# A change to a kernel

A Trainium2 kernel in raw Bass. Each change is traced through the code before it is run; then its result is given, and at the end why.

## The inputs

From the reference program:

~~~python
kernel_name = 'mk_decoder_postln_d4_seqx_r8_5c126a'
~~~

The reference program's inputs, by name, type and shape:

~~~text
x: float32 [8, 128, 128]
ctx_768: float32 [8, 77, 96]
mask_BxS_bf1: bool [8, 128]
mask_BxS2_bf1: bool [8, 77]
L0_attn_Wq: float32 [128, 128]
L0_attn_Wk: float32 [128, 128]
L0_attn_Wv: float32 [128, 128]
L0_xattn_Wq: float32 [128, 1024]
L0_xattn_Wk: float32 [96, 1024]
L0_xattn_Wv: float32 [96, 1024]
L0_xattn_Wo: float32 [1024, 128]
L0_xattn_bo: float32 [128]
L0_ffn_W1: float32 [128, 512]
L0_ffn_b1: float32 [512]
L0_ffn_A1: float32 [3, 128, 8]
L0_ffn_B1: float32 [3, 8, 512]
L0_ffn_R1: float32 [128, 3]
L0_ffn_W2: float32 [512, 128]
L0_ffn_b2: float32 [128]
L0_ffn_A2: float32 [3, 512, 8]
L0_ffn_B2: float32 [3, 8, 128]
L0_ffn_R2: float32 [512, 3]
L1_attn_qkv_w: float32 [384, 128]
L1_attn_qkv_b: float32 [384]
L1_attn_proj_w: float32 [128, 128]
L1_attn_proj_b: float32 [128]
L1_xattn_Wq: float32 [128, 1024]
L1_xattn_Wk: float32 [96, 1024]
L1_xattn_Wv: float32 [96, 1024]
L1_xattn_Wo: float32 [1024, 128]
L1_xattn_bo: float32 [128]
L1_ffn_clip_x: float32 [1]
L1_ffn_clip_down: float32 [1]
L1_ffn_w_gate: float32 [352, 128]
L1_ffn_w_up: float32 [352, 128]
L1_ffn_w_down: float32 [128, 352]
L2_attn_Wq: float32 [128, 128]
L2_attn_Wk: float32 [128, 128]
L2_attn_Wv: float32 [256, 128]
L2_attn_Wg: float32 [256, 128]
L2_attn_Wo: float32 [128, 256]
L2_attn_g_norm_w: float32 [64]
L2_xattn_Wq: float32 [128, 128]
L2_xattn_Wk: float32 [96, 128]
L2_xattn_Wv: float32 [96, 128]
L2_xattn_W_film_in: float32 [128, 256]
L2_xattn_b_film_in: float32 [256]
L2_xattn_W_film_out: float32 [128, 256]
L2_xattn_b_film_out: float32 [256]
L2_xattn_g_norm_in: float32 [128]
L2_xattn_b_norm_in: float32 [128]
L2_xattn_g_norm_out: float32 [128]
L2_xattn_b_norm_out: float32 [128]
L2_xattn_g_ffn: float32 [128]
L2_xattn_b_ffn: float32 [128]
L2_xattn_W1: float32 [128, 512]
L2_xattn_b1: float32 [512]
L2_xattn_W2: float32 [512, 128]
L2_xattn_b2: float32 [128]
L2_xattn_log_dt: float32 [128]
L2_xattn_A_re: float32 [128, 64]
L2_xattn_A_im: float32 [128, 64]
L2_xattn_C_re: float32 [128, 64]
L2_xattn_C_im: float32 [128, 64]
L2_xattn_D_skip: float32 [128]
L2_xattn_mod_gate: float32 []
L2_ffn_Wg: float32 [16, 128]
L2_ffn_We_gate: float32 [16, 64, 128]
L2_ffn_We_up: float32 [16, 64, 128]
L2_ffn_We_down: float32 [16, 128, 64]
L2_ffn_Ws_gate: float32 [256, 128]
L2_ffn_Ws_up: float32 [256, 128]
L2_ffn_Ws_down: float32 [128, 256]
L2_ffn_Wsg: float32 [1, 128]
L3_attn_wq: float32 [128, 128]
L3_attn_wk: float32 [128, 128]
L3_attn_wv: float32 [128, 128]
L3_attn_wo: float32 [128, 128]
L3_xattn_Wq: float32 [128, 512]
L3_xattn_Wk: float32 [96, 512]
L3_xattn_Wv: float32 [96, 512]
L3_xattn_Wo: float32 [512, 128]
L3_xattn_bo: float32 [128]
L3_ffn_W_r: float32 [128, 128]
L3_ffn_W_k: float32 [128, 128]
L3_ffn_W_v: float32 [128, 128]
L3_ffn_mu_r: float32 [128]
L3_ffn_mu_k: float32 [128]
~~~

## The kernel

This version passes the check below. Parts that the changes do not touch are left out, as marked.

~~~python
from contextlib import ExitStack
import concourse.bass as bass
from concourse import mybir
F32 = mybir.dt.float32
ALU = mybir.AluOpType
ACT = mybir.ActivationFunctionType
AX = mybir.AxisListType.X
B, S, D = 8, 128, 128
SK, DC = 77, 96
SLOTS = range(4)
HALVES = B // len(SLOTS)
GH = 8
DH = 64
# ... lines 14 to 33 left out
LATE = {
    "l2a_w": (128, 512), "l2a_vg": (128, 512), "l2a_wo": (128, 256), "l2a_cos": (128, 128),
    "l2a_sin": (128, 128), "l2a_decay": (128, 512), "l2a_gn": (128, 256),
# ... lines 37 to 45 left out
    "ident": (128, 128), "center": (128, 128), "mean": (128, 128),
# ... lines 47 to 53 left out
LOAD_ORDER = [
    ["cols", "l0a_w", "ident", "center", "mean", "ones_row"],
# ... lines 56 to 60 left out
    ["heads", "l2a_w", "l2a_vg", "l2a_wo", "l2a_cos", "l2a_sin", "l2a_decay", "l2a_gn"],
    ["l2x_wq", "l2x_wk", "l2x_wv", "l2x_film", "l2x_filmb", "l2x_w1", "l2x_b1", "l2x_w2"],
    ["l2f_wr", "l2f_gate", "l2f_up", "l2f_down", "l2f_sel"],
    ["l3a_w", "l3a_wv", "l3a_wo", "l3a_cos", "l3a_sin"],
    ["l3x_wq", "l3x_wk", "l3x_wv", "l3x_wo"],
    ["l3f_w"],
]
LOAD_NAMES = ["l0a", "l0x", "l0f", "l1a", "l1x", "l1f", "l2a", "l2x", "l2f", "l3a", "l3x", "l3f"]
LOAD_LAST = ["l2f", "l3a", "l3x", "l3f"]
def st_norm(p):
    return f"pe:{p}cent act:{p}sq pe:{p}var act:{p}lnv act:{p}rstd dve:{p}x".split()
def st_l0a():
    return """pe:l0a.proj act:l0a.qkv pe:l0a.logits dve:l0a.max act:l0a.exp dve:l0a.rsum dve:l0a.probs
        pe:l0a.probsT act:l0a.probsTc pe:l0a.av dve:l0a.y""".split()
def st_cross(p, heads):
# ... lines 76 to 82 stand in the diff
def st_mole():
    steps = []
    for k in "12":
        q = f"l0f.{k}."
        steps += f"""pe:{q}gz dve:{q}max act:{q}exp dve:{q}rsum dve:{q}gates dve:{q}zg pe:{q}zT act:{q}zTc
            pe:{q}base""".split()
        steps += [f"act:{q}relu"] if k == "1" else []
    return steps + ["dve:l0f.y"]
def st_flow():
    return """pe:l1a.qkv act:l1a.expqk act:l1a.lnqk act:l1a.qk dve:l1a.sumse dve:l1a.mix act:l1a.vc
        pe:l1a.in_out dve:l1a.recip dve:l1a.qr dve:l1a.kr dve:l1a.sums2e dve:l1a.mix2 pe:l1a.conserved
        dve:l1a.clip act:l1a.expsink dve:l1a.clip2 dve:l1a.srcmax act:l1a.expsrc act:l1a.lnsink act:l1a.sink
        dve:l1a.srcr dve:l1a.vcomp pe:l1a.kvT act:l1a.kvTc pe:l1a.kv dve:l1a.kvm pe:l1a.av
        dve:l1a.o pe:l1a.proj dve:l1a.y""".split()
def st_ffn_up():
    return """dve:l1f.q1 dve:l1f.q2 dve:l1f.q3 pe:l1f.gu act:l1f.silu dve:l1f.h dve:l1f.hmax""".split()
# ... lines 99 to 106 stand in the diff
    return ["pe:l2x.qk", "pe:l2x.v", "act:l2x.qc", "dve:l2x.kc", "pe:l2x.scores", "dve:l2x.vc", "dve:l2x.scaled",
            "pool:l2x.work", *top, *"""dve:l2x.nmax act:l2x.exp dve:l2x.picked dve:l2x.sum
            dve:l2x.rsum dve:l2x.rmean pool:l2x.probs dve:l2x.mean pe:l2x.meanT act:l2x.meanTc pe:l2x.ct act:l2x.ctc
            pe:l2x.film act:l2x.filmc pe:l2x.cent act:l2x.sq pe:l2x.var act:l2x.lnv act:l2x.rstd
            dve:l2x.x1 dve:l2x.modm dve:l2x.mod0 dve:l2x.mod pe:l2x.uT act:l2x.usave""".split()]
def st_film_out():
    return """dve:l2y.modm dve:l2y.mod dve:l2y.xt""".split() + st_norm("l2yn.") \
        + "dve:l2y.h pe:l2y.w1 act:l2y.gelu pe:l2y.w2 dve:l2y.t".split() + st_norm("l2ym.") \
        + ["dve:l2y.xg", "dve:l2y.y"]
def st_moe():
    steps = """pe:l2f.route dve:l2f.nmax act:l2f.exp act:l2f.expw dve:l2f.w1 dve:l2f.w dve:l2f.top dve:l2f.two
        dve:l2f.cut dve:l2f.sel dve:l2f.sum dve:l2f.rsum dve:l2f.gates pe:l2f.gT act:l2f.gTc""".split()
    for g in range(5):
        steps += [f"pe:l2f.gu{g}", f"act:l2f.silu{g}", f"dve:l2f.u{g}", f"dve:l2f.hw{g}"]
    return steps + ["pe:l2f.down", "dve:l2f.y"]
def st_l3a():
    return """pe:l3a.proj act:l3a.v dve:l3a.cos dve:l3a.sin pool:l3a.rot pe:l3a.logits dve:l3a.max dve:l3a.nmax
        act:l3a.exp dve:l3a.rsum dve:l3a.probs pe:l3a.probsT act:l3a.probsTc pe:l3a.av act:l3a.out pe:l3a.wo
# ... lines 125 to 130 left out
class Events:
# ... lines 132 to 140 left out
        self.last = {}
    def rank(self, name):
        return self.ranks[name]
    def value(self, eng, n, s):
        return (n + s // 4 * self.total[eng]) * (16 if eng == "sp" else 1)
    def after(self, name, s):
        eng, n = self.where[name]
        return self.sems[eng][s % 4], self.value(eng, n, s)
    def done(self, name, s):
        eng, n = self.where[name]
        assert self.last.get((eng, s), 0) == n - 1, f"{name} is out of order"
        self.last[eng, s] = n
        return self.sems[eng][s % 4], 16 if eng == "sp" else 1
# ... lines 154 to 157 left out
    def staggered(self, me, program, *others):
# ... lines 159 to 164 left out
        programs = [*others, *[slot(n) for n in SLOTS]]
        at = [next(q, None) for q in programs]
        while any(r is not None for r in at):
            n = min((n for n, r in enumerate(at) if r is not None), key=lambda n: (at[n], n))
            at[n] = next(programs[n], None)
class Memory:
    def __init__(self, nc, ctx):
        def sb(name, shape):
            return ctx.enter_context(nc.sbuf_tensor(name, shape, F32))
        self.w = {}
        self.early = sb("early", [128, 128 * 128])
        self.late = sb("late", [128, sum(c for _, c in LATE.values())])
        for region, sizes in ((self.early, EARLY), (self.late, LATE)):
            at = 0
            for n, (r, c) in sizes.items():
                self.w[n] = region[0:r, at:at + c]
                at += c
        self.toeplitz = self.early[:, :].rearrange("p (d t) -> p d t", d=D)
# ... lines 183 to 189 stand in the diff
        self.x = [self.x_all[:, b, :] for b in range(B)]
        self.ctx = [self.ctx_all[:, b, :] for b in range(B)]
        self.small = HALVES * [sb(f"small{s}", [128, 96]) for s in SLOTS]
        self.eps = sb("eps", [128, 4])
        self.maxima = sb("maxima", [128, 2 * B + 16])
        self.taps = sb("taps", [128, 2 * S - 1])
        self.omu = sb("omu", [128, 2])
        self.neg_bias = sb("neg_bias", [128, 2])
        self.masks = ctx.enter_context(nc.sbuf_tensor("masks", [128, B * SK + B], mybir.dt.uint8))
        self.ps = HALVES * [ctx.enter_context(nc.psum_tensor(f"ps{s}", [128, 2, 512], F32)) for s in SLOTS]
    def col(self, name):
        return self.w["cols"][:, COL[name]:COL[name] + 1]
def build(nc, dram, out, taps_dram, y_dram):
    with ExitStack() as ctx:
        M = Memory(nc, ctx)
        W = M.w
        mm, tr = nc.tensor.matmul, nc.tensor.transpose
        V = nc.vector
        G = nc.gpsimd
        ident = W["ident"]
        loaded = {n: ctx.enter_context(nc.semaphore(f"loaded_{n}")) for n in ["inputs", *LOAD_NAMES]}
# ... lines 211 to 216 stand in the diff
        y_stored = ctx.enter_context(nc.semaphore("y_stored"))
        y_back = ctx.enter_context(nc.semaphore("y_back"))
        toeplitz_loaded = ctx.enter_context(nc.semaphore("toeplitz_loaded"))
        sems = {e: [ctx.enter_context(nc.semaphore(f"{e}_done{s}")) for s in SLOTS]
                for e in ("pe", "act", "dve", "pool", "sp")}
        nums = [q.num for v in sems.values() for q in v]
        cleared = range(min(nums), max(nums) + 1)
        assert len(cleared) == len(nums)
        def A(s):
            return M.ps[s][:, 0, :]
        def Bk(s):
            return M.ps[s][:, 1, :]
        def wk(s, a, n, rows=128):
            return M.work[0:rows, s % 4, a:a + n]
# ... lines 231 to 234 left out
        def r3(ap, a):
            return ap.rearrange("p (a b) -> p a b", a=a)
        table = {"exp_ln": False}
        def act_fn(out, src, func, **kw):
            if func in (ACT.Silu, ACT.Gelu, ACT.Sin):
                table["exp_ln"] = False
            elif func in (ACT.Exp, ACT.Ln) and not table["exp_ln"]:
                nc.scalar.preload_act_table_set("natural_log_exp_and_others")
                table["exp_ln"] = True
            return nc.scalar.activation(out, src, func, **kw)
        def norm_pe(pe, E, s, p, y):
# ... lines 246 to 249 left out
            pe.wait_ge(*E.after(p + "sq", s))
            mm(A(s)[:, 128:256], W["mean"], M.sq[s][:, :], start=True, stop=True).then_inc(*E.done(p + "var", s))
        def norm_act(act, E, s, p):
            yield E.rank(p + "sq")
            act.wait_ge(*E.after(p + "cent", s))
            act_fn(M.sq[s][:, :], A(s)[:, 0:128], ACT.Square).then_inc(*E.done(p + "sq", s))
            yield E.rank(p + "lnv")
            act.wait_ge(*E.after(p + "var", s))
            act_fn(M.rstd[s][:, :], A(s)[:, 128:256], ACT.Ln, bias=M.eps[:, 0:1]).then_inc(*E.done(p + "lnv", s))
            yield E.rank(p + "rstd")
            act.wait_ge(*E.after(p + "lnv", s))
            act_fn(M.rstd[s][:, :], M.rstd[s][:, :], ACT.Exp, scale=-0.5).then_inc(*E.done(p + "rstd", s))
# ... lines 262 to 265 left out
        def l0a_pe(pe, E, s):
# ... lines 267 to 279 left out
            pe.wait_ge(*E.after("l0a.probs", s))
            tr(Bk(s)[:, 128:256], wk(s, 384, 128), ident).then_inc(*E.done("l0a.probsT", s))
# ... lines 282 to 285 left out
        def l0a_act(act, E, s):
            yield E.rank("l0a.qkv")
            act.wait_ge(*E.after("l0a.proj", s))
            act_fn(wk(s, 0, 384), A(s)[:, 0:384], ACT.Copy).then_inc(*E.done("l0a.qkv", s))
            yield E.rank("l0a.exp")
            act.wait_ge(*E.after("l0a.max", s))
            act_fn(wk(s, 384, 128), Bk(s)[:, 0:128], ACT.Exp, bias=sm(s, 0, 1), accum_out=sm(s, 1, 1))\
# ... lines 293 to 295 left out
            act_fn(wk(s, 512, 128), Bk(s)[:, 128:256], ACT.Copy).then_inc(*E.done("l0a.probsTc", s))
        def l0a_dve(dve, E, s):
            yield E.rank("l0a.max")
            dve.wait_ge(*E.after("l0a.logits", s))
            V.tensor_reduce(sm(s, 0, 1), Bk(s)[:, 0:128], AX, ALU.max, negate=True).then_inc(*E.done("l0a.max", s))
            yield E.rank("l0a.rsum")
            dve.wait_ge(*E.after("l0a.exp", s))
            V.reciprocal(sm(s, 2, 1), sm(s, 1, 1)).then_inc(*E.done("l0a.rsum", s))
            yield E.rank("l0a.probs")
            dve.wait_ge(*E.after("l0a.rsum", s))
            V.tensor_scalar(wk(s, 384, 128), wk(s, 384, 128), sm(s, 2, 1), D ** -0.5, ALU.mult, ALU.mult)\
                .then_inc(*E.done("l0a.probs", s))
# ... lines 308 to 313 stand in the diff
            for g in range(heads // GH):
                q = f"{p}.{g}."
                yield E.rank(q + "q")
                pe.wait_ge(*E.after(x, s))
                if g:
                    pe.wait_ge(*E.after(f"{p}.{g - 1}.out", s))
                for j in range(4):
                    c = (4 * g + j) * 128
                    last = mm(A(s)[:, j * 128:j * 128 + 128], W[p + "_wq"][:, c:c + 128], M.x[s][:, :],
                              start=True, stop=True)
                last.then_inc(*E.done(q + "q", s))
                yield E.rank(q + "k")
                if g:
                    pe.wait_ge(*E.after(f"{p}.{g - 1}.probsTb", s))
                for j in range(4):
                    c = (4 * g + j) * 128
                    last = mm(Bk(s)[:, j * SK:j * SK + SK], W[p + "_wk"][:, c:c + 128], M.ctx[s][:, :],
                              start=True, stop=True)
                last.then_inc(*E.done(q + "k", s))
                yield E.rank(q + "v")
                pe.wait_ge(*E.after(q + "qc", s))
                mm(A(s)[0:SK, :], M.ctx[s][:, :], W[p + "_wv"][:, g * 512:g * 512 + 512], start=True, stop=True)\
# ... lines 336 to 352 stand in the diff
                pe.wait_ge(*E.after(q + "probsTb", s))
# ... lines 354 to 367 stand in the diff
            for g in range(heads // GH):
                q = f"{p}.{g}."
# ... lines 370 to 396 stand in the diff
                yield E.rank(q + "sub")
                dve.wait_ge(*E.after(q + "max", s))
                V.tensor_tensor(probs.rearrange("p (a h k) -> p a h k", a=2, h=4), scores,
                                bc(sm(s, 0, GH).rearrange("p (a h k) -> p a h k", a=2, h=4), [128, 2, 4, SK]),
                                ALU.subtract).then_inc(*E.done(q + "sub", s))
                yield E.rank(q + "sum")
                dve.wait_ge(*E.after(q + "exp", s))
                V.tensor_reduce(sm(s, 8, GH), r3(probs, GH), AX, ALU.add).then_inc(*E.done(q + "sum", s))
                yield E.rank(q + "rsum")
                dve.wait_ge(*E.after(q + "sum", s))
# ... lines 407 to 413 stand in the diff
                                   ALU.add, ALU.add).then_inc(*E.done(p + ".y", s))
        def cross_pool(pool, E, s, p, heads):
            for g in range(heads // GH):
# ... lines 417 to 423 stand in the diff
            if s == 0:
                pe.wait_ge(loaded["l0f"], count["l0f"])
            for k, chunks, at in (("1", 1, 0), ("2", 4, 128)):
                q = f"l0f.{k}."
                gz = A(s)[:, 0:27] if k == "1" else Bk(s)[:, 128:155]
                yield E.rank(q + "gz")
                pe.wait_ge(*E.after(x if k == "1" else "l0f.1.relu", s))
                for c in range(chunks):
                    src = M.x[s][:, :] if k == "1" else wk(s, 160 + c * 128, 128)
                    last = mm(gz, src, W[f"l0f_ar{k}"][:, c * 27:c * 27 + 27], start=(c == 0), stop=(c == chunks - 1))
                last.then_inc(*E.done(q + "gz", s))
                yield E.rank(q + "zT")
                pe.wait_ge(*E.after(q + "zg", s))
                tr(Bk(s)[0:25, 256:384], wk(s, 0, 25), ident).then_inc(*E.done(q + "zT", s))
# ... lines 438 to 451 left out
        def mole_act(act, E, s):
            for k in "12":
# ... lines 454 to 457 left out
                act_fn(sm(s, 4, 3), gz[:, 24:27], ACT.Exp, bias=sm(s, 0, 1), accum_out=sm(s, 1, 1))\
# ... lines 459 to 461 left out
                act_fn(wk(s, 32, 128, 25), Bk(s)[0:25, 256:384], ACT.Copy).then_inc(*E.done(q + "zTc", s))
# ... lines 463 to 466 left out
        def mole_dve(dve, E, s, x):
            for k in "12":
# ... lines 469 to 484 left out
                V.tensor_tensor(r3(wk(s, 0, 24), 3), r3(gz[:, 0:24], 3),
# ... lines 486 to 490 left out
        def flow_pe(pe, E, s, x):
# ... lines 492 to 508 left out
            tr(A(s)[:, 0:128], wk(s, 128, 128), ident)
            tr(A(s)[:, 128:256], wk(s, 896, 128), ident).then_inc(*E.done("l1a.kvT", s))
# ... lines 511 to 519 left out
        def flow_act(act, E, s):
            yield E.rank("l1a.expqk")
            act.wait_ge(*E.after("l1a.qkv", s))
            act_fn(wk(s, 0, 128), A(s)[:, 0:128], ACT.Exp, scale=-1.0, bias=M.neg_bias[:, 0:1])
            act_fn(wk(s, 128, 128), A(s)[:, 128:256], ACT.Exp, scale=-1.0, bias=M.neg_bias[:, 1:2])\
# ... lines 525 to 527 left out
            act_fn(wk(s, 0, 256), wk(s, 0, 256), ACT.Ln, bias=M.eps[:, 1:2]).then_inc(*E.done("l1a.lnqk", s))
            yield E.rank("l1a.qk")
            act.wait_ge(*E.after("l1a.lnqk", s))
            act_fn(wk(s, 0, 128), wk(s, 0, 128), ACT.Exp, scale=-1.0, accum_out=sm(s, 0, 1))
            act_fn(wk(s, 128, 128), wk(s, 128, 128), ACT.Exp, scale=-1.0, accum_out=sm(s, 1, 1))\
                .then_inc(*E.done("l1a.qk", s))
            yield E.rank("l1a.vc")
            act_fn(wk(s, 256, 128), A(s)[:, 256:384], ACT.Identity, bias=M.col("l1a_bv")).then_inc(*E.done("l1a.vc", s))
            yield E.rank("l1a.expsink")
            act.wait_ge(*E.after("l1a.clip", s))
            act_fn(wk(s, 1024, 128), Bk(s)[:, 256:384], ACT.Exp, scale=-1.0, bias=M.eps[:, 2:3])\
# ... lines 539 to 541 left out
            act_fn(wk(s, 896, 128), wk(s, 896, 128), ACT.Exp, bias=sm(s, 8, 1), accum_out=sm(s, 9, 1))\
# ... lines 543 to 545 left out
            act_fn(wk(s, 1024, 128), wk(s, 1024, 128), ACT.Ln, bias=M.eps[:, 1:2]).then_inc(*E.done("l1a.lnsink", s))
            yield E.rank("l1a.sink")
            act.wait_ge(*E.after("l1a.lnsink", s))
            act_fn(wk(s, 1024, 128), wk(s, 1024, 128), ACT.Exp, scale=-1.0).then_inc(*E.done("l1a.sink", s))
            yield E.rank("l1a.kvTc")
            act.wait_ge(*E.after("l1a.kvT", s))
            act_fn(wk(s, 1152, 256), A(s)[:, 0:256], ACT.Copy).then_inc(*E.done("l1a.kvTc", s))
        def flow_dve(dve, E, s, x):
            yield E.rank("l1a.sumse")
            dve.wait_ge(*E.after("l1a.qk", s))
# ... lines 556 to 594 left out
            dve.wait_ge(*E.after("l1a.vc", s))
# ... lines 596 to 617 left out
        def ffn_up_act(act, E, s):
            yield E.rank("l1f.silu")
            act.wait_ge(*E.after("l1f.gu", s))
            act_fn(wk(s, 128, 384), A(s)[:, 0:384], ACT.Silu).then_inc(*E.done("l1f.silu", s))
        def ffn_up_dve(dve, E, s):
# ... lines 623 to 634 left out
            dve.wait_ge(*E.after("l1f.silu", s))
# ... lines 636 to 640 left out
        def ffn_down_pe(pe, E, s):
            yield E.rank("l1f.down")
            pe.wait_ge(*E.after("l1f.r3", s))
# ... lines 644 to 647 left out
        def ffn_down_dve(dve, E, s):
# ... lines 649 to 655 left out
            yield E.rank("l1f.r3")
            dve.wait_ge(*E.after("l1f.r2", s))
            V.tensor_scalar(wk(s, 0, 384), wk(s, 0, 384), -QMAX - 1.0, M.maxima[:, 18:19], ALU.max, ALU.mult)\
                .then_inc(*E.done("l1f.r3", s))
# ... lines 660 to 662 left out
        def ret_pe(pe, E, s, x):
            if s == 0:
                pe.wait_ge(loaded["l2a"], count["l2a"])
            yield E.rank("l2a.qk")
# ... lines 667 to 670 left out
            last.then_inc(*E.done("l2a.qk", s))
            yield E.rank("l2a.vg")
            mm(Bk(s), M.x[s][:, :], W["l2a_vg"], start=True, stop=True).then_inc(*E.done("l2a.vg", s))
            yield E.rank("l2a.scores")
            pe.wait_ge(*E.after("l2a.qheads", s))
            mm(A(s), wk(s, 640, 128), wk(s, 2560, 512), start=True, stop=True).then_inc(*E.done("l2a.scores", s))
            yield E.rank("l2a.o")
            pe.wait_ge(*E.after("l2a.decayed", s))
            pe.wait_ge(*E.after("l2a.vgc", s))
            for h in range(4):
                last = mm(Bk(s)[:, h * 64:h * 64 + 64], wk(s, 1280 + h * 128, 128), wk(s, 768 + h * 64, 64),
                          start=True, stop=True)
            last.then_inc(*E.done("l2a.o", s))
            yield E.rank("l2a.ogT")
            pe.wait_ge(*E.after("l2a.og", s))
            tr(A(s)[:, 0:128], wk(s, 2304, 128), ident)
            tr(A(s)[:, 128:256], wk(s, 2432, 128), ident).then_inc(*E.done("l2a.ogT", s))
            yield E.rank("l2a.wo")
            pe.wait_ge(*E.after("l2a.ogTc", s))
            mm(Bk(s)[:, 256:384], W["l2a_wo"][:, 0:128], wk(s, 2560, 128), start=True, stop=False)
            mm(Bk(s)[:, 256:384], W["l2a_wo"][:, 128:256], wk(s, 2688, 128), start=False, stop=True)\
                .then_inc(*E.done("l2a.wo", s))
        def ret_act(act, E, s):
# ... lines 694 to 702 stand in the diff
            yield E.rank("l2a.lnms")
            act.wait_ge(*E.after("l2a.ms", s))
            act_fn(sm(s, 4, 4), sm(s, 0, 4), ACT.Ln, scale=1.0 / 64, bias=M.eps[:, 0:1]).then_inc(*E.done("l2a.lnms", s))
            yield E.rank("l2a.rms")
            act.wait_ge(*E.after("l2a.lnms", s))
            act_fn(sm(s, 8, 4), sm(s, 4, 4), ACT.Exp, scale=-0.5).then_inc(*E.done("l2a.rms", s))
            yield E.rank("l2a.ogTc")
            act.wait_ge(*E.after("l2a.ogT", s))
            act_fn(wk(s, 2560, 256), A(s)[:, 0:256], ACT.Copy).then_inc(*E.done("l2a.ogTc", s))
        def rotate_dve(dve, E, s, p, qk, tab):
            yield E.rank(p + "cos")
            a = A(s).rearrange("p (j w n) -> p j w n", j=2, w=2)
            dve.wait_ge(*E.after(qk, s))
            V.tensor_tensor(r3(wk(s, 0, 256), 2), a[:, :, 0, :],
                            bc(W[tab + "_cos"].rearrange("p (a n) -> p a n", a=1), [128, 2, 128]), ALU.mult)\
                .then_inc(*E.done(p + "cos", s))
            yield E.rank(p + "sin")
            V.tensor_tensor(r3(wk(s, 256, 256), 2), a[:, :, 1, :],
                            bc(W[tab + "_sin"].rearrange("p (a n) -> p a n", a=1), [128, 2, 128]), ALU.mult)\
                .then_inc(*E.done(p + "sin", s))
        def rotate_pool(pool, E, s, p):
            yield E.rank(p + "rot")
            pool.wait_ge(*E.after(p + "sin", s))
            G.tensor_tensor(wk(s, 512, 256), wk(s, 0, 256), wk(s, 256, 256), ALU.add).then_inc(*E.done(p + "rot", s))
        def ret_dve(dve, E, s, x):
            if s == 0:
                dve.wait_ge(loaded["l2a"], count["l2a"])
            yield from rotate_dve(dve, E, s, "l2a.", "l2a.qk", "l2a")
            yield E.rank("l2a.decayed")
            dve.wait_ge(*E.after("l2a.scores", s))
            V.tensor_tensor(wk(s, 1280, 512), A(s), W["l2a_decay"], ALU.mult).then_inc(*E.done("l2a.decayed", s))
            yield E.rank("l2a.ms")
            dve.wait_ge(*E.after("l2a.sq", s))
            V.tensor_reduce(sm(s, 0, 4), r3(wk(s, 1792, 256), 4), AX, ALU.add).then_inc(*E.done("l2a.ms", s))
            yield E.rank("l2a.on")
            dve.wait_ge(*E.after("l2a.rms", s))
            V.tensor_tensor(r3(wk(s, 2304, 256), 4), r3(Bk(s)[:, 0:256], 4),
# ... lines 740 to 742 left out
            dve.wait_ge(*E.after("l2a.on", s))
            dve.wait_ge(*E.after("l2a.gw", s))
            V.tensor_tensor(wk(s, 2304, 256), wk(s, 2304, 256), wk(s, 2048, 256), ALU.mult).then_inc(*E.done("l2a.og", s))
            yield E.rank("l2a.y")
            dve.wait_ge(*E.after("l2a.wo", s))
            V.tensor_tensor(M.y[s][:, :], Bk(s)[:, 256:384], M.x[s][:, :], ALU.add).then_inc(*E.done("l2a.y", s))
        def ret_pool(pool, E, s):
            if s == 0:
                pool.wait_ge(loaded["l2a"], count["l2a"])
            yield from rotate_pool(pool, E, s, "l2a.")
            yield E.rank("l2a.qheads")
            pool.wait_ge(*E.after("l2a.rot", s))
# ... lines 755 to 763 stand in the diff
            yield E.rank("l2x.qk")
            pe.wait_ge(*E.after(x, s))
            mm(A(s)[:, 0:128], W["l2x_wq"], M.x[s][:, :], start=True, stop=True)
            mm(A(s)[:, 128:128 + SK], W["l2x_wk"], M.ctx[s][:, :], start=True, stop=True).then_inc(*E.done("l2x.qk", s))
            yield E.rank("l2x.v")
            mm(Bk(s)[0:SK, 0:128], M.ctx[s][:, :], W["l2x_wv"], start=True, stop=True).then_inc(*E.done("l2x.v", s))
            yield E.rank("l2x.scores")
            pe.wait_ge(*E.after("l2x.qc", s))
            pe.wait_ge(*E.after("l2x.kc", s))
            mm(A(s)[:, 0:4 * SK], wk(s, 0, 128), wk(s, 2409, 4 * SK), start=True, stop=True)\
                .then_inc(*E.done("l2x.scores", s))
            yield E.rank("l2x.meanT")
            pe.wait_ge(*E.after("l2x.mean", s))
            tr(Bk(s)[0:SK, 128:256], wk(s, 1308, SK), ident).then_inc(*E.done("l2x.meanT", s))
            yield E.rank("l2x.ct")
            pe.wait_ge(*E.after("l2x.meanTc", s))
            pe.wait_ge(*E.after("l2x.vc", s))
# ... lines 781 to 792 left out
            pe.wait_ge(*E.after("l2x.sq", s))
            mm(Bk(s)[:, 128:256], W["mean"], M.sq[s][:, :], start=True, stop=True).then_inc(*E.done("l2x.var", s))
            yield E.rank("l2x.uT")
            pe.wait_ge(*E.after("l2x.mod", s))
            tr(A(s)[:, 0:128], wk(s, 2409, 128), ident).then_inc(*E.done("l2x.uT", s))
        def film_act(act, E, s):
            yield E.rank("l2x.qc")
            act.wait_ge(*E.after("l2x.qk", s))
            act_fn(wk(s, 0, 128), A(s)[:, 0:128], ACT.Copy).then_inc(*E.done("l2x.qc", s))
            yield E.rank("l2x.exp")
            act.wait_ge(*E.after("l2x.nmax", s))
            for h in range(4):
                last = act_fn(wk(s, 1000 + h * SK, SK), wk(s, 384 + h * SK, SK), ACT.Exp, bias=sm(s, 40 + h, 1))
# ... lines 806 to 808 left out
            act_fn(wk(s, 1385, 128, SK), Bk(s)[0:SK, 128:256], ACT.Copy).then_inc(*E.done("l2x.meanTc", s))
            yield E.rank("l2x.ctc")
            act.wait_ge(*E.after("l2x.ct", s))
            act_fn(wk(s, 1513, 128), Bk(s)[:, 256:384], ACT.Copy).then_inc(*E.done("l2x.ctc", s))
            yield E.rank("l2x.filmc")
            act.wait_ge(*E.after("l2x.film", s))
            act_fn(wk(s, 1641, 256), A(s)[:, 0:256], ACT.Copy, scale=M.col("gate"))
            act_fn(M.carried[:, s, 128:384], A(s)[:, 256:512], ACT.Copy, scale=M.col("gate"))\
                .then_inc(*E.done("l2x.filmc", s))
            yield E.rank("l2x.sq")
            act.wait_ge(*E.after("l2x.cent", s))
            act_fn(M.sq[s][:, :], Bk(s)[:, 0:128], ACT.Square).then_inc(*E.done("l2x.sq", s))
            yield E.rank("l2x.lnv")
            act.wait_ge(*E.after("l2x.var", s))
            act_fn(M.rstd[s][:, :], Bk(s)[:, 128:256], ACT.Ln, bias=M.eps[:, 0:1]).then_inc(*E.done("l2x.lnv", s))
            yield E.rank("l2x.rstd")
            act.wait_ge(*E.after("l2x.lnv", s))
            act_fn(M.rstd[s][:, :], M.rstd[s][:, :], ACT.Exp, scale=-0.5).then_inc(*E.done("l2x.rstd", s))
            yield E.rank("l2x.usave")
            act.wait_ge(*E.after("l2x.uT", s))
            act_fn(M.carried[:, s, 0:128], A(s)[:, 0:128], ACT.Copy)\
                .then_inc(*E.done("l2x.usave", s))
        def film_dve(dve, E, s):
            yield E.rank("l2x.kc")
            dve.wait_ge(*E.after("l2x.qk", s))
            dve.wait_ge(*E.after("l2x.qc", s))
            V.tensor_tensor(r3(wk(s, 2409, 4 * SK), 4), bc(r3(A(s)[:, 128:128 + SK], 1), [128, 4, SK]),
                            bc(W["heads"].rearrange("p (h k) -> p h k", k=1), [128, 4, SK]), ALU.mult)\
                .then_inc(*E.done("l2x.kc", s))
            yield E.rank("l2x.vc")
            dve.wait_ge(*E.after("l2x.v", s))
            V.tensor_copy(wk(s, 205, 128, SK), Bk(s)[0:SK, 0:128]).then_inc(*E.done("l2x.vc", s))
            yield E.rank("l2x.scaled")
            dve.wait_ge(*E.after("l2x.scores", s))
            mask = W["l2x_maskf"].rearrange("p (b k) -> p b k", b=B)[:, s:s + 1, :]
            V.scalar_tensor_tensor(r3(wk(s, 384, 4 * SK), 4), r3(A(s)[:, 0:4 * SK], 4), 32 ** -0.5,
                                   bc(mask, [128, 4, SK]), ALU.mult, ALU.add).then_inc(*E.done("l2x.scaled", s))
            for r in range(TOP_K // 8):
                yield E.rank(f"l2x.top{r}")
                dve.wait_ge(*E.after("l2x.work" if r == 0 else f"l2x.cut{r - 1}", s))
# ... lines 849 to 867 left out
            V.tensor_reduce(sm(s, 80, 4), r3(wk(s, 1000, 4 * SK), 4), AX, ALU.add).then_inc(*E.done("l2x.sum", s))
# ... lines 869 to 876 left out
            dve.wait_ge(*E.after("l2x.probs", s))
# ... lines 878 to 895 left out
        def film_pool(pool, E, s):
            yield E.rank("l2x.work")
            pool.wait_ge(*E.after("l2x.scaled", s))
            G.tensor_copy(wk(s, 692, 4 * SK), wk(s, 384, 4 * SK)).then_inc(*E.done("l2x.work", s))
            yield E.rank("l2x.probs")
            pool.wait_ge(*E.after("l2x.rmean", s))
            G.tensor_tensor(r3(wk(s, 1000, 4 * SK), 4), r3(wk(s, 1000, 4 * SK), 4),
                            bc(sm(s, 88, 4).rearrange("p (h k) -> p h k", k=1), [128, 4, SK]), ALU.mult)\
                .then_inc(*E.done("l2x.probs", s))
# ... lines 905 to 959 left out
        def moe_pe(pe, E, s, x):
# ... lines 961 to 967 left out
            tr(Bk(s)[0:17, 0:128], sm(s, 44, 17), ident).then_inc(*E.done("l2f.gT", s))
# ... lines 969 to 984 left out
        def moe_act(act, E, s):
            yield E.rank("l2f.exp")
            act.wait_ge(*E.after("l2f.nmax", s))
            act_fn(sm(s, 0, 16), A(s)[:, 0:16], ACT.Exp, bias=sm(s, 80, 1)).then_inc(*E.done("l2f.exp", s))
            yield E.rank("l2f.expw")
            act_fn(sm(s, 60, 1), A(s)[:, 16:17], ACT.Exp, scale=-1.0).then_inc(*E.done("l2f.expw", s))
            yield E.rank("l2f.gTc")
            act.wait_ge(*E.after("l2f.gT", s))
            act_fn(wk(s, 0, 128, 17), Bk(s)[0:17, 0:128], ACT.Copy).then_inc(*E.done("l2f.gTc", s))
            for g in range(5):
                yield E.rank(f"l2f.silu{g}")
                act.wait_ge(*E.after(f"l2f.gu{g}", s))
                act_fn(wk(s, 128, 256), A(s)[:, 0:256], ACT.Silu).then_inc(*E.done(f"l2f.silu{g}", s))
        def moe_dve(dve, E, s, x):
# ... lines 999 to 1032 left out
            for g in range(5):
                yield E.rank(f"l2f.u{g}")
                dve.wait_ge(*E.after(f"l2f.silu{g}", s))
# ... lines 1036 to 1044 left out
        def l3a_pe(pe, E, s, x):
# ... lines 1046 to 1054 left out
            pe.wait_ge(*E.after("l3a.rot", s))
# ... lines 1056 to 1059 left out
            pe.wait_ge(*E.after("l3a.probs", s))
            tr(Bk(s)[:, 256:384], wk(s, 896, 128), ident).then_inc(*E.done("l3a.probsT", s))
# ... lines 1062 to 1067 left out
        def l3a_act(act, E, s):
            yield E.rank("l3a.v")
            act.wait_ge(*E.after("l3a.proj", s))
            act_fn(wk(s, 768, 128), Bk(s)[:, 0:128], ACT.Copy).then_inc(*E.done("l3a.v", s))
            yield E.rank("l3a.exp")
            act.wait_ge(*E.after("l3a.nmax", s))
            act_fn(wk(s, 896, 128), Bk(s)[:, 128:256], ACT.Exp, bias=sm(s, 1, 1), scale=D ** -0.5,
# ... lines 1075 to 1077 left out
            act_fn(wk(s, 1024, 128), Bk(s)[:, 256:384], ACT.Copy).then_inc(*E.done("l3a.probsTc", s))
            yield E.rank("l3a.out")
            act.wait_ge(*E.after("l3a.av", s))
            act_fn(wk(s, 1152, 128), Bk(s)[:, 384:512], ACT.Copy).then_inc(*E.done("l3a.out", s))
        def l3a_dve(dve, E, s, x):
# ... lines 1083 to 1094 left out
            yield E.rank("l3a.probs")
            dve.wait_ge(*E.after("l3a.rsum", s))
            V.tensor_scalar(wk(s, 896, 128), wk(s, 896, 128), sm(s, 3, 1), None, ALU.mult)\
                .then_inc(*E.done("l3a.probs", s))
# ... lines 1099 to 1113 left out
        def mixffn_act(act, E, s):
            yield E.rank("l3f.expr")
            act.wait_ge(*E.after("l3f.rk", s))
            act_fn(wk(s, 512, 128), A(s)[:, 0:128], ACT.Exp, scale=-1.0).then_inc(*E.done("l3f.expr", s))
# ... lines 1118 to 1122 left out
            act_fn(wk(s, 512, 128), wk(s, 512, 128), ACT.Ln, bias=M.eps[:, 1:2]).then_inc(*E.done("l3f.lnr", s))
            yield E.rank("l3f.r")
            act.wait_ge(*E.after("l3f.lnr", s))
            act_fn(wk(s, 512, 128), wk(s, 512, 128), ACT.Exp, scale=-1.0).then_inc(*E.done("l3f.r", s))
# ... lines 1127 to 1148 left out
        def store_pe(pe, E, s, x):
            yield E.rank("out.T")
            pe.wait_ge(*E.after(x, s))
            tr(A(s)[:, 256:384], M.x[s][:, :], ident).then_inc(*E.done("out.T", s))
        def store_act(act, E, s):
            yield E.rank("out.c")
            act.wait_ge(*E.after("out.T", s))
            act_fn(M.sq[s][:, :], A(s)[:, 256:384], ACT.Copy).then_inc(*E.done("out.c", s))
        def store_sp(sp, E, s):
            yield E.rank("out.stored")
            sp.wait_ge(*E.after("out.c", s))
            sp.dma_start(out[s, :, :], M.sq[s][:, :])\
# ... lines 1161 to 1176 left out
        def prep_dve_steps(dve):
# ... lines 1178 to 1187 left out
            V.memset(M.eps[:, 0:1], LN_EPS)
            V.memset(M.eps[:, 1:2], 1.0)
            V.memset(M.eps[:, 2:3], -FLOW_EPS)
            V.memset(M.eps[:, 3:4], 0.0)
# ... lines 1192 to 1269 left out
            scale = tmp[:, 30, 0:8]
            raw = W["l1f_gate"], W["l1f_up"], W["l1f_down"]
            for v in range(2):
                V.tensor_reduce(scale[:, 3 * v:3 * v + 3], r3(raw[v], 3), AX, ALU.max, apply_absolute_value=True)
            yield from link(V.tensor_reduce(scale[:, 6:7], raw[2], AX, ALU.max, apply_absolute_value=True))
            yield from link(ts(scale[:, 0:7], scale[:, 0:7], 1.0 / QMAX, 1e-30, ALU.mult, ALU.max))
            inv = tmp[:, 31, 0:8]
            yield from link(V.reciprocal(inv[:, 0:7], scale[:, 0:7]))
# ... lines 1278 to 1283 left out
            for src, v, at, w in parts:
                last = ts(q_raw[:, at:at + w], q_raw[:, at:at + w], -QMAX - 1.0, scale[:, v:v + 1], ALU.max, ALU.mult)
            yield from link(last)
            marks["quant"] = n[0]
        def prep_act_steps(act):
            yield -5
            act.wait_ge(loaded["l0a"], count["l0a"])
            act_fn(tmp[:, 39, 0:1], M.col("log_dt"), ACT.Exp).then_inc(prep_act, 1)
            yield -1
            act.wait_ge(prep_dve, marks["angles"])
            act_fn(tmp[:, 5, :], tmp[:, 0, :], ACT.Exp).then_inc(prep_act, 1)
            act_fn(tmp[:, 6, :], tmp[:, 3, :], ACT.Sin).then_inc(prep_act, 1)
            act_fn(tmp[:, 7, :], tmp[:, 4, :], ACT.Sin).then_inc(prep_act, 1)
        def prep_pool_steps(pool):
            for a in range(8):
# ... lines 1299 to 1303 left out
                G.tensor_tensor(prod[a % 2], zpow[:, :, :, :].rearrange("p b c n -> p b (c n)"),
# ... lines 1305 to 1308 left out
        E = Events(sems, SKEW["A"],
            st_l0a(), st_norm("n0a."), st_cross("l0x", 16), st_norm("n0x."), st_mole(),
            st_norm("n0f."), st_flow(), st_norm("n1a."), st_cross("l1x", 16), st_norm("n1x."),
            ["dve:xmax"])
        with nc.Block() as block:
# ... lines 1314 to 1332 left out
            def _(act):
                table["exp_ln"] = False
                def program(s):
                    yield from l0a_act(act, E, s)
                    yield from norm_act(act, E, s, "n0a.")
                    yield from cross_act(act, E, s, "l0x", 16)
                    yield from norm_act(act, E, s, "n0x.")
                    yield from mole_act(act, E, s)
                    yield from norm_act(act, E, s, "n0f.")
                    yield from flow_act(act, E, s)
                    yield from norm_act(act, E, s, "n1a.")
                    yield from cross_act(act, E, s, "l1x", 16)
                    yield from norm_act(act, E, s, "n1x.")
# ... lines 1346 to 1351 stand in the diff
                E.staggered(pool, program, prep_pool_steps(pool))
            @block.tensor
            def _(pe):
                def program(s):
                    yield from l0a_pe(pe, E, s)
                    yield from norm_pe(pe, E, s, "n0a.", "l0a.y")
                    yield from cross_pe(pe, E, s, "l0x", 16, "n0a.x")
                    yield from norm_pe(pe, E, s, "n0x.", "l0x.y")
                    yield from mole_pe(pe, E, s, "n0x.x")
                    yield from norm_pe(pe, E, s, "n0f.", "l0f.y")
                    yield from flow_pe(pe, E, s, "n0f.x")
# ... lines 1363 to 1378 left out
        def quant_scale(at, clip, out_at):
            mx, cur = M.maxima, M.small[0]
            dve_step, act_step, pool_step, pe_step = chain
            with nc.Block() as block:
# ... lines 1383 to 1389 left out
                def _(pe):
                    if out_at == 16:
                        for v in range(9):
                            last = tr(M.ps[v // 3][:, 0, v % 3 * 128:v % 3 * 128 + 128],
                                      q_raw[:, v * 128:v * 128 + 128], ident)
                        last.then_inc(pe_step, 1)
                @block.scalar
                def _(act):
                    nc.scalar.activation(cur[:, 0:1], M.col(clip), ACT.Exp, scale=-1.0).then_inc(act_step, 1)
                    if out_at == 16:
                        act.wait_ge(pe_step, 1)
                        for k, name in enumerate(("l1f_gateT", "l1f_upT", "l1f_downT")):
                            nc.scalar.activation(W[name], M.ps[k][:, 0, 0:384], ACT.Copy).then_inc(act_step, 1)
                @block.gpsimd
                def _(pool):
                    pool.wait_ge(dve_step, 1)
                    G.partition_all_reduce(cur[:, 2:3], cur[:, 1:2], 128, bass.bass_isa.ReduceOp.max)\
# ... lines 1407 to 1422 left out
        E = Events(sems, SKEW["B"], st_ffn_up())
# ... lines 1424 to 1447 left out
        E = Events(sems, SKEW["C"], st_ffn_down(), st_norm("n1f."), st_ret(), st_norm("n2a."),
                   st_film())
# ... lines 1450 to 1485 left out
        y_rows = M.work[:, :, :].rearrange("p a b -> p (a b)")[:, 0:32 * S]
        with nc.Block() as block:
            @block.tensor
            def _(pe):
                pe.wait_ge(toeplitz_loaded, 16)
                for bank in range(8):
                    for j in range(4):
                        for g in range(4):
                            d = 32 * g + 4 * bank + j
                            last = mm(M.ps[bank // 2][32 * g:32 * g + B, bank % 2, j * 128:j * 128 + 128],
# ... lines 1496 to 1498 left out
            def _(dve):
                for bank in range(0, 8, 2):
                    dve.wait_ge(pe_step, bank + 1)
                    V.tensor_copy(y_rows[:, bank * 512:bank * 512 + 512], M.ps[bank // 2][:, 0, :]).then_inc(dve_step, 1)
            @block.scalar
            def _(act):
                for bank in range(1, 8, 2):
                    act.wait_ge(pe_step, bank + 1)
                    nc.scalar.activation(y_rows[:, bank * 512:bank * 512 + 512], M.ps[bank // 2][:, 1, :], ACT.Copy)\
# ... lines 1508 to 1519 left out
        E = Events(sems, SKEW["E"],
            st_film_out(), st_norm("n2x."), st_moe(), st_norm("n2f."), st_l3a(),
            st_norm("n3a."), st_cross("l3x", 8), st_norm("n3x."), st_mixffn(), st_norm("n3f."), st_store())
        with nc.Block() as block:
            @block.tensor
            def _(pe):
                def program(s):
# ... lines 1527 to 1532 left out
                    yield from cross_pe(pe, E, s, "l3x", 8, "n3a.x")
                    yield from norm_pe(pe, E, s, "n3x.", "l3x.y")
# ... lines 1535 to 1539 left out
            def _(act):
                table["exp_ln"] = False
                def program(s):
# ... lines 1543 to 1548 left out
                    yield from cross_act(act, E, s, "l3x", 8)
# ... lines 1550 to 1555 left out
            def _(dve):
                def program(s):
                    yield from film_out_dve(dve, E, s)
                    yield from norm_dve(dve, E, s, "n2x.")
                    yield from moe_dve(dve, E, s, "n2x.x")
                    yield from norm_dve(dve, E, s, "n2f.")
                    yield from l3a_dve(dve, E, s, "n2f.x")
                    yield from norm_dve(dve, E, s, "n3a.")
                    yield from cross_dve(dve, E, s, "l3x", 8)
                    yield from norm_dve(dve, E, s, "n3x.")
                    yield from mixffn_dve(dve, E, s, "n3x.x")
                    yield from norm_dve(dve, E, s, "n3f.")
# ... lines 1568 to 1573 stand in the diff
                E.staggered(pool, program)
            @block.sync
            def _(sp):
                def program(s):
                    yield from store_sp(sp, E, s)
                E.staggered(sp, program)
        nc.all_engine_barrier(sems_to_clear=cleared)
def constants(np):
    f = np.float32
    eye = np.eye(128, dtype=f)
    c = {"ident": eye, "center": eye - f(1 / 128), "mean": np.full((128, 128), 1 / 128, f),
         "ones_row": np.ones((1, 128), f), "heads": np.kron(np.eye(4, dtype=f), np.ones((32, 1), f)),
# ... lines 1586 to 1589 left out
    c["l2a_cos"], c["l2a_sin"] = np.cos(ang), np.sin(ang) * sign
# ... lines 1591 to 1597 left out
    c["l3a_cos"], c["l3a_sin"] = np.cos(ang), np.sin(ang) * np.tile(np.array([-1, 1], f), 64)[:, None]
# ... lines 1599 to 1605 left out
def lay_out(np, a):
# ... lines 1607 to 1615 left out
    for p, n in (("l0x", "L0"), ("l1x", "L1"), ("l3x", "L3")):
        for q in ("q", "k", "v"):
            w[f"{p}_w{q}"] = a[f"{n}_xattn_W{q}"]
        w[p + "_wo"] = chunks(a[n + "_xattn_Wo"])
# ... lines 1620 to 1635 left out
    w["l2a_gn"] = np.broadcast_to(a["L2_attn_g_norm_w"].reshape(1, 1, 64), (128, 4, 64)).reshape(128, 256)
# ... lines 1637 to 1676 left out
~~~

## The check

Each version is built for the chip and then run in the instruction-level simulator with its race detector on. The run must end, and the outputs must be finite and agree with the reference within bounds. A version can fail by a data race, a semaphore race, a deadlock, NaN or inf, wrong values, a read of memory that it has not written, or a refusal by the build. The simulator fills memory that was never written with NaN and refuses most reads of bytes that still belong to an earlier tile.

## Change 1, to the kernel above

~~~diff
--- before.py
+++ after.py
@@ -76,7 +76,7 @@
     steps = []
     for g in range(heads // GH):
         q = f"{p}.{g}."
-        steps += f"""pe:{q}q act:{q}qc pe:{q}k dve:{q}kc pe:{q}v act:{q}vc pe:{q}scores dve:{q}max dve:{q}sub
+        steps += f"""pe:{q}q act:{q}qc pe:{q}k dve:{q}kc act:{q}kca pe:{q}v act:{q}vc pe:{q}scores dve:{q}max dve:{q}sub
             act:{q}exp dve:{q}sum dve:{q}rsum pool:{q}norm pe:{q}probsT act:{q}probsTa dve:{q}probsTb pe:{q}av
             act:{q}out""".split()
     return steps + [f"pe:{p}.wo", f"dve:{p}.y"]
@@ -99,8 +99,8 @@
 def st_ffn_down():
     return "dve:l1f.r1 dve:l1f.r2 dve:l1f.r3 pe:l1f.down dve:l1f.y".split()
 def st_ret():
-    return """pe:l2a.qk pe:l2a.vg dve:l2a.cos dve:l2a.sin act:l2a.vgc pool:l2a.rot pool:l2a.qheads act:l2a.silu
-        pe:l2a.scores dve:l2a.decayed pool:l2a.gw pe:l2a.o act:l2a.sq dve:l2a.ms act:l2a.lnms act:l2a.rms
+    return """pe:l2a.qk pe:l2a.vg dve:l2a.cos dve:l2a.sin act:l2a.vgc pool:l2a.rot pool:l2a.qheads act:l2a.expg act:l2a.lng act:l2a.sig
+        pe:l2a.scores dve:l2a.decayed pool:l2a.gn pool:l2a.gw pe:l2a.o act:l2a.sq dve:l2a.ms act:l2a.lnms act:l2a.rms
         dve:l2a.on dve:l2a.og pe:l2a.ogT act:l2a.ogTc pe:l2a.wo dve:l2a.y""".split()
 def st_film():
     top = [f"dve:l2x.{n}{r}" for r in range(TOP_K // 8) for n in ("top", "cut")]
@@ -183,7 +183,7 @@
         self.x_all = sb("x_all", [128, B, S])
         self.ctx_all = sb("ctx_all", [DC, B, SK])
         self.carried = sb("carried", [128, B, 384])
-        self.work = sb("work", [128, 4, 3176])
+        self.work = sb("work", [128, 4, 3280])
         self.y = HALVES * [sb(f"y{s}", [128, S]) for s in SLOTS]
         self.sq = HALVES * [sb(f"sq{s}", [128, S]) for s in SLOTS]
         self.rstd = HALVES * [sb(f"rstd{s}", [128, S]) for s in SLOTS]
@@ -211,6 +211,7 @@
         count = {n: 16 * len(g) for n, g in zip(LOAD_NAMES, LOAD_ORDER)}
         count["inputs"] = 16 * 2
         ssm_in = ctx.enter_context(nc.semaphore("ssm_in"))
+        k_zeroed = ctx.enter_context(nc.semaphore("k_zeroed"))
         masks_in = ctx.enter_context(nc.semaphore("masks_in"))
         prep_dve, prep_act, prep_pool = (ctx.enter_context(nc.semaphore(f"prep_{e}")) for e in ("dve", "act", "pool"))
         taps_stored = ctx.enter_context(nc.semaphore("taps_stored"))
@@ -308,6 +309,15 @@
             yield E.rank("l0a.y")
             dve.wait_ge(*E.after("l0a.av", s))
             V.tensor_tensor(M.y[s][:, :], Bk(s)[:, 256:384], M.x[s][:, :], ALU.add).then_inc(*E.done("l0a.y", s))
+        HEADS_T = (0, 2152)
+        def k_pairs(s):
+            return wk(s, 2664, 8 * SK).rearrange("p (j h k) -> p j h k", j=4, h=2)
+        def zero_k(pool, phases):
+            for s in SLOTS:
+                G.memset(k_pairs(s)[DH:, :, 0, :], 0.0)
+                last = G.memset(k_pairs(s)[0:DH, :, 1, :], 0.0)
+            last.then_inc(k_zeroed, 1)
+            pool.wait_ge(k_zeroed, phases)
         def cross_pe(pe, E, s, p, heads, x):
             if s == 0:
                 pe.wait_ge(loaded[p], count[p])
@@ -336,17 +346,18 @@
                     .then_inc(*E.done(q + "v", s))
                 yield E.rank(q + "scores")
                 pe.wait_ge(*E.after(q + "kc", s))
+                pe.wait_ge(*E.after(q + "kca", s))
+                if g == 0 and s < 4:
+                    pe.wait_ge(k_zeroed, 2 if p == "l3x" else 1)
                 pe.wait_ge(*E.after(q + "vc", s))
-                for j in range(GH):
-                    pair, r = j // 2, j % 2 * DH
-                    last = mm(M.ps[s][:, j % 2, pair * SK:pair * SK + SK],
-                              M.work[r:r + DH, s % 4, pair * 128:pair * 128 + 128],
-                              M.work[r:r + DH, s % 4, 512 + pair * SK:512 + pair * SK + SK], start=True, stop=True)
+                for j in range(4):
+                    last = mm(M.ps[s][:, j // 2, j % 2 * 2 * SK:(j % 2 + 1) * 2 * SK], wk(s, j * 128, 128),
+                              wk(s, 2664 + j * 2 * SK, 2 * SK), start=True, stop=True)
                 last.then_inc(*E.done(q + "scores", s))
                 yield E.rank(q + "probsT")
                 pe.wait_ge(*E.after(q + "norm", s))
                 for j in range(GH):
-                    last = tr(M.ps[s][0:SK, j // 4, j % 4 * 128:j % 4 * 128 + 128], wk(s, 1536 + j * SK, SK), ident)
+                    last = tr(M.ps[s][0:SK, j // 4, j % 4 * 128:j % 4 * 128 + 128], wk(s, 1024 + j * SK, SK), ident)
                 last.then_inc(*E.done(q + "probsT", s))
                 yield E.rank(q + "av")
                 pe.wait_ge(*E.after(q + "probsTa", s))
@@ -354,14 +365,14 @@
                 for j in range(GH):
                     pair, r = j // 2, j % 2 * DH
                     last = mm(M.ps[s][r:r + DH, 0, pair * 128:pair * 128 + 128],
-                              wk(s, 1024 + j * DH, DH, SK), wk(s, (j % 2 * 4 + pair) * 128, 128, SK),
+                              wk(s, 512 + j * DH, DH, SK), wk(s, HEADS_T[j // 4] + j % 4 * 128, 128, SK),
                               start=True, stop=True)
                 last.then_inc(*E.done(q + "av", s))
             yield E.rank(p + ".wo")
             pe.wait_ge(*E.after(f"{p}.{heads // GH - 1}.out", s))
             n = heads // 2
             for j in range(n):
-                last = mm(Bk(s)[:, 0:128], W[p + "_wo"][:, j * 128:j * 128 + 128], wk(s, 2152 + j * 128, 128),
+                last = mm(Bk(s)[:, 0:128], W[p + "_wo"][:, j * 128:j * 128 + 128], wk(s, 1640 + j * 128, 128),
                           start=(j == 0), stop=(j == n - 1))
             last.then_inc(*E.done(p + ".wo", s))
         def cross_act(act, E, s, p, heads):
@@ -370,27 +381,30 @@
                 yield E.rank(q + "qc")
                 act.wait_ge(*E.after(q + "q", s))
                 act_fn(wk(s, 0, 512), A(s), ACT.Copy).then_inc(*E.done(q + "qc", s))
+                yield E.rank(q + "kca")
+                act.wait_ge(*E.after(q + "k", s))
+                act_fn(k_pairs(s)[DH:, :, 1, :], r3(Bk(s)[DH:, 0:4 * SK], 4), ACT.Copy).then_inc(*E.done(q + "kca", s))
                 yield E.rank(q + "vc")
                 act.wait_ge(*E.after(q + "v", s))
-                act_fn(wk(s, 1024, 512, SK), A(s)[0:SK, :], ACT.Copy).then_inc(*E.done(q + "vc", s))
+                act_fn(wk(s, 512, 512, SK), A(s)[0:SK, :], ACT.Copy).then_inc(*E.done(q + "vc", s))
                 yield E.rank(q + "exp")
                 act.wait_ge(*E.after(q + "sub", s))
-                act_fn(wk(s, 1536, GH * SK), wk(s, 1536, GH * SK), ACT.Exp, scale=DH ** -0.5)\
+                act_fn(wk(s, 1024, GH * SK), wk(s, 1024, GH * SK), ACT.Exp, scale=DH ** -0.5)\
                     .then_inc(*E.done(q + "exp", s))
                 yield E.rank(q + "probsTa")
                 act.wait_ge(*E.after(q + "probsT", s))
                 act_fn(wk(s, 0, 512, SK), A(s)[0:SK, :], ACT.Copy).then_inc(*E.done(q + "probsTa", s))
                 yield E.rank(q + "out")
                 act.wait_ge(*E.after(q + "av", s))
-                act_fn(wk(s, 2152 + g * 512, 512), A(s), ACT.Copy).then_inc(*E.done(q + "out", s))
+                act_fn(wk(s, 1640 + g * 512, 512), A(s), ACT.Copy).then_inc(*E.done(q + "out", s))
         def cross_dve(dve, E, s, p, heads):
             for g in range(heads // GH):
                 q = f"{p}.{g}."
                 scores = M.ps[s][:, :, 0:4 * SK].rearrange("p a (h k) -> p a h k", h=4)
-                probs = wk(s, 1536, GH * SK)
+                probs = wk(s, 1024, GH * SK)
                 yield E.rank(q + "kc")
                 dve.wait_ge(*E.after(q + "k", s))
-                V.tensor_copy(wk(s, 512, 4 * SK), Bk(s)[:, 0:4 * SK]).then_inc(*E.done(q + "kc", s))
+                V.tensor_copy(k_pairs(s)[0:DH, :, 0, :], r3(Bk(s)[0:DH, 0:4 * SK], 4)).then_inc(*E.done(q + "kc", s))
                 yield E.rank(q + "max")
                 dve.wait_ge(*E.after(q + "scores", s))
                 V.tensor_reduce(r3(sm(s, 0, GH), 2), scores, AX, ALU.max).then_inc(*E.done(q + "max", s))
@@ -407,7 +421,7 @@
                 V.reciprocal(sm(s, 16, GH), sm(s, 8, GH)).then_inc(*E.done(q + "rsum", s))
                 yield E.rank(q + "probsTb")
                 dve.wait_ge(*E.after(q + "probsT", s))
-                V.tensor_copy(wk(s, 512, 512, SK), Bk(s)[0:SK, :]).then_inc(*E.done(q + "probsTb", s))
+                V.tensor_copy(wk(s, HEADS_T[1], 512, SK), Bk(s)[0:SK, :]).then_inc(*E.done(q + "probsTb", s))
             yield E.rank(p + ".y")
             dve.wait_ge(*E.after(p + ".wo", s))
             V.scalar_tensor_tensor(M.y[s][:, :], Bk(s)[:, 0:128], M.col(p + "_bo"), M.x[s][:, :],
@@ -417,7 +431,7 @@
                 q = f"{p}.{g}."
                 yield E.rank(q + "norm")
                 pool.wait_ge(*E.after(q + "rsum", s))
-                pr = r3(wk(s, 1536, GH * SK), GH)
+                pr = r3(wk(s, 1024, GH * SK), GH)
                 G.tensor_tensor(pr, pr, bc(sm(s, 16, GH).rearrange("p (h k) -> p h k", k=1), [128, GH, SK]),
                                 ALU.mult).then_inc(*E.done(q + "norm", s))
         def mole_pe(pe, E, s, x):
@@ -694,9 +708,15 @@
             yield E.rank("l2a.vgc")
             act.wait_ge(*E.after("l2a.vg", s))
             act_fn(wk(s, 768, 512), Bk(s), ACT.Copy).then_inc(*E.done("l2a.vgc", s))
-            yield E.rank("l2a.silu")
+            yield E.rank("l2a.expg")
             act.wait_ge(*E.after("l2a.vgc", s))
-            act_fn(wk(s, 2048, 256), wk(s, 1024, 256), ACT.Silu).then_inc(*E.done("l2a.silu", s))
+            act_fn(wk(s, 2048, 256), wk(s, 1024, 256), ACT.Exp, scale=-1.0).then_inc(*E.done("l2a.expg", s))
+            yield E.rank("l2a.lng")
+            act.wait_ge(*E.after("l2a.expg", s))
+            act_fn(wk(s, 2048, 256), wk(s, 2048, 256), ACT.Ln, bias=M.eps[:, 1:2]).then_inc(*E.done("l2a.lng", s))
+            yield E.rank("l2a.sig")
+            act.wait_ge(*E.after("l2a.lng", s))
+            act_fn(wk(s, 2048, 256), wk(s, 2048, 256), ACT.Exp, scale=-1.0).then_inc(*E.done("l2a.sig", s))
             yield E.rank("l2a.sq")
             act.wait_ge(*E.after("l2a.o", s))
             act_fn(wk(s, 1792, 256), Bk(s)[:, 0:256], ACT.Square).then_inc(*E.done("l2a.sq", s))
@@ -755,9 +775,14 @@
             G.tensor_tensor(r3(wk(s, 2560, 512), 4), bc(r3(wk(s, 512, 128), 1), [128, 4, 128]),
                             bc(W["heads"].rearrange("p (h k) -> p h k", k=1), [128, 4, 128]), ALU.mult)\
                 .then_inc(*E.done("l2a.qheads", s))
+            yield E.rank("l2a.gn")
+            pool.wait_ge(*E.after("l2a.vgc", s))
+            pool.wait_ge(*E.after("l2a.expg", s))
+            G.tensor_tensor(wk(s, 1024, 256), wk(s, 1024, 256), W["l2a_gn"], ALU.mult).then_inc(*E.done("l2a.gn", s))
             yield E.rank("l2a.gw")
-            pool.wait_ge(*E.after("l2a.silu", s))
-            G.tensor_tensor(wk(s, 2048, 256), wk(s, 2048, 256), W["l2a_gn"], ALU.mult).then_inc(*E.done("l2a.gw", s))
+            pool.wait_ge(*E.after("l2a.sig", s))
+            pool.wait_ge(*E.after("l2a.gn", s))
+            G.tensor_tensor(wk(s, 2048, 256), wk(s, 2048, 256), wk(s, 1024, 256), ALU.mult).then_inc(*E.done("l2a.gw", s))
         def film_pe(pe, E, s, x):
             if s == 0:
                 pe.wait_ge(loaded["l2x"], count["l2x"])
@@ -1346,6 +1371,7 @@
                 E.staggered(act, program, prep_act_steps(act))
             @block.gpsimd
             def _(pool):
+                zero_k(pool, 1)
                 def program(s):
                     yield from cross_pool(pool, E, s, "l0x", 16)
                     yield from cross_pool(pool, E, s, "l1x", 16)
@@ -1568,6 +1594,7 @@
                 E.staggered(dve, program)
             @block.gpsimd
             def _(pool):
+                zero_k(pool, 2)
                 def program(s):
                     yield from rotate_pool(pool, E, s, "l3a.")
                     yield from cross_pool(pool, E, s, "l3x", 8)
~~~

### Trace

1. The diff, hunk by hunk.
- `st_cross`: adds `act:kca` after `dve:kc`.
- `st_ret`: `silu` becomes `expg`, `lng`, `sig`; adds `pool:gn` before `gw`.
- `work`: 3176 to 3280 columns per slot.
- New semaphore `k_zeroed`.
- `HEADS_T`, `k_pairs` (columns 2664 on), `zero_k`.
- `cross_pe`: four full-height score matmuls, probs at 1024, v at 512, out at 1640.
- `cross_act`, `cross_dve`, `cross_pool`: the same offsets; K is split between ACT and DVE.
- `ret_act` and `ret_pool`: the sigmoid chain and the separate gate product.
- Blocks A and E: `zero_k(pool, 1)` and `zero_k(pool, 2)`.

2. Width. `k_pairs` covers 2664 + 8*77 = 3280, exactly the new width. Growth is 104*4*4 = 1664 bytes per partition. Most of `LATE` is left out, so no total can be formed.

3. Layout inside one cross slot: q 0..512, v 512..1024, probs 1024..1640, out g=0 1640..2152, out g=1 2152..2664, K 2664..3280. The transposed probs go to 0..512 and 2152..2664. Does `probsTb` collide with `out` for g=1? `out` waits on `av`, which has by then read 2152..2664. For g=0 `out` goes to 1640. `probsTb` of g=1 waits on `probsT` of g=1, a PE instruction after `av` of g=0, and matmuls complete in program order. `wo` reads 1640 + j*128 up to 2664 for n=8, and 1640..2152 for `l3x` with n=4. All of it was written by `out`.

4. Reuse of 0..512 and 512..1024. `qc` of g=1 follows `q` of g=1, which waits on `out` of g=0, itself after `av` of g=0. `vc` of g=1 follows `v` of g=1, also after `av` of g=0 on PE. `sub` of g=1 overwrites 1024..1640 after the scores of g=1, so after `probsT` of g=0. These close.

5. Block-diagonal K. For pair j the rhs is `wk(s, 2664 + j * 2 * SK, 2 * SK)`. In it h=0 has K in rows 0..63 (`kc`) and zeros in rows 64..127 (first memset); h=1 has zeros in rows 0..63 (second memset) and K in rows 64..127 (`kca`). All 128 x 154 cells have a writer. The lhsT holds heads 2j and 2j+1 in the two row halves, so each column block gets one head's product.

6. Head order. Pair j writes bank j//2 at (j%2)*154. Head 0 is bank 0 column 0, head 3 is bank 0 column 231, head 4 is bank 1 column 0, head 7 is bank 1 column 231. So probs are in natural order. `probsT` puts head j at bank j//4, column j%4*128, and `av` reads `HEADS_T[j // 4] + j % 4 * 128`. Head 5: bank 1 column 128, copied to 2152+128, and read there. The output row half r = j%2*64 and pair are unchanged. The old `j%2*4+pair` permutation is replaced on both sides.

7. PSUM accumulation. Two score matmuls per bank, each start=True and stop=True, use disjoint columns (0..154, 154..308). Each overwrites and nothing accumulates afterwards, so a cleared bit does no harm.

8. Do `kc` and `kca` collide on bank B? Both may read it together after `k`. DVE reads partitions 0..63 and ACT reads 64..127. The Trainium skill's PSUM page makes the conflict per bank and 32-partition quadrant, and reports different quadrants of one bank clean for two engines. The quadrants are 0,1 against 2,3, so this closes. The scores overwrite bank B only after `E.after(q + "kc", s)` and `E.after(q + "kca", s)`; bank A after `vc`.

9. Event order. ACT runs qc, kca, vc, exp, probsTa, out, as the list has it. In retention ACT runs vgc, expg, lng, sig, sq, and pool runs rot, qheads, gn, gw; both match. Every wait names an earlier list entry, so no cycle appears among them. The prep ranks are partly left out.

10. `k_zeroed`. Block A raises it to 1, block E to 2. PE waits for 1 in `l0x` and `l1x`, for 2 in `l3x`, at g=0 and s<4. The increment is on the last of eight memsets only. Does it cover the others? Each Q7 core takes its shares in order and completion needs all eight cores, so the upper-half memsets are done too. The semaphore is created outside the `sems` range, so the contiguity assertion and clearing are untouched. Batches 4..7 follow on PE after slots 0..3 waited.

11. Do the zeros survive between uses? Printed block A users of `wk` reach 1408 (`kvTc`), and cross itself stops at 2664 apart from K. Later batches rewrite only the K quarters. Block C writes 2560..3072 (`qheads`), but block E zeroes again. In E the printed accesses of `moe`, `l3a` and `l3f` stay below 2664. Parts of `film_out`, `moe` and `mixffn` are left out.

12. `y_rows` is the first 4096 flattened columns: all 3280 of slot 0 and 816 of slot 1. The E memsets overwrite part of slot 0. The store of `y_rows` and its wait are left out, as is the destination of the `y_back` load; the printed lines show no access left open.

13. New kc against the memset: `kc` does not wait on `k_zeroed`, but it writes [0:64, :, 0] and [0:64, :, 1] is the memset's; ACT and the other memset are also disjoint. No shared byte.

14. Retention. sig = exp(-ln(1 + exp(-g))), with `M.eps[:, 1:2]` set to 1.0, is the sigmoid. `gn` overwrites 1024..1280 after waiting on `expg`, the only ACT reader of g. `l2a.o` reads 768..1024 and 1280..1792, outside it. `gw` waits on `sig` and `gn`, and `og` on `gw`. The product g * gn * sigmoid equals the old silu * gn. Film's exp into 1000.. comes after `l2a.y`, hence after `gw`. `l2a_gn` is covered by the pool's load wait at s=0.

15. Operands: memset on SBUF from pool, PSUM reads only by ACT and DVE, and input and output starting at partition 0 or 64 alike. All are legal.

16. Weighing. No fault is found in the printed lines. The riskiest new access is the zeroed quarters read by `scores`, closed by `pe.wait_ge(k_zeroed, 2 if p == "l3x" else 1)` and the two K waits. What remains is unseen columns above 2664 in block E and the SBUF total. The forecast is a pass.

Verdict before the run: it passes the check (chance of passing: 77 in 100).

### Result

The version passed the check.

## Why change 1 passed

A near version failed with a data race:

~~~text
RaceCondition: Serialization hazard (Pool instruction with Q7 core 0 writing SBUF partitions 64-79 then Pool instruction with Q7 core 4 writing SBUF partitions 64-79): the earlier instruction is Pool instruction #113 and engine Pool is only synchronized with Pool instructions through #106 when the current instruction issues; two Q7 cores both reading, or both writing, the same 16 SBUF partitions at the same time can corrupt data and hang the Pool engine (seen on trn2 hardware). Make the Pool engine wait for the earlier instruction's completion before it issues the current one.
Earlier instruction:
[cut]
~~~

From that version to this one:

~~~diff
--- before.py
+++ after.py
@@ -313,9 +313,10 @@
         def k_pairs(s):
             return wk(s, 2664, 8 * SK).rearrange("p (j h k) -> p j h k", j=4, h=2)
-        def zero_k():
+        def zero_k(pool, phases):
             for s in SLOTS:
                 G.memset(k_pairs(s)[DH:, :, 0, :], 0.0)
                 last = G.memset(k_pairs(s)[0:DH, :, 1, :], 0.0)
             last.then_inc(k_zeroed, 1)
+            pool.wait_ge(k_zeroed, phases)
         def cross_pe(pe, E, s, p, heads, x):
             if s == 0:
@@ -1371,5 +1372,5 @@
             @block.gpsimd
             def _(pool):
-                zero_k()
+                zero_k(pool, 1)
                 def program(s):
                     yield from cross_pool(pool, E, s, "l0x", 16)
@@ -1594,5 +1595,5 @@
             @block.gpsimd
             def _(pool):
-                zero_k()
+                zero_k(pool, 2)
                 def program(s):
                     yield from rotate_pool(pool, E, s, "l3a.")
~~~

The easiest place to break was the Pool queue just after `zero_k`. `G.memset(k_pairs(s)[DH:, :, 0, :], 0.0)` starts at partition 64. The message shows the rule: a Pool compute instruction counts its Q7 cores from the operand's start partition, so core 0 writes partitions 64-79 here. In a later full-height Pool instruction core 4 writes those partitions. Queue order does not hold core 4 back, since the Trainium skill's GPSIMD page says consecutive Pool instructions are no barrier between cores.

The line that keeps it right is `pool.wait_ge(k_zeroed, phases)`, after `last.then_inc(k_zeroed, 1)`. Pool issues nothing more until the last memset has completed. `k_zeroed` reaches 1 in the first call and 2 in the second, matching `zero_k(pool, 1)` and `zero_k(pool, 2)`.

The near version differs only in lacking this wait and its arguments. It failed with core 0, then core 4, writing 64-79. Instruction #113 is likely one of the `[DH:]` memsets. The later instruction is cut: likely `l3a.rot` in block E, whose printed wait is only on `l3a.sin`. The message calls the hazard seen on trn2; this kernel on a chip is not run.

The memsets need no wait among themselves: each spans 64 partitions, so cores 0-3 serve both halves and the two halves share no partition.

The trace in hindsight. The steps on layout, K halves and `k_zeroed` for PE (3 to 8 and 10) carried the forecast and recount correctly, as do the sums in steps 2 and 12: 3280 columns, eight memsets, 4096 = 3280 + 816. However, the trace never examined the memsets against later Pool instructions: step 10 weighed only the memsets' own order, for PE's wait, step 13 compared the memsets only with `kc` and ACT, and step 16 named the PE waits as what closes the riskiest access, passing over `pool.wait_ge(k_zeroed, phases)`. Steps 2, 11 and 12 rested on left-out lines: the space total, other users above column 2664, and the `y_rows` store. For this build and simulator run, the pass settles the space and finds no race or wrong value there.

To carry over. When a change adds Pool compute instructions starting at a partition other than 0, count the Q7 cores from that start and check that a Pool wait or an explicit drain covers their completion before an instruction in which another core reads the same 16 partitions that they read, or writes the same 16 that they write.
